# A change to a kernel

A Trainium2 kernel in raw Bass. Each change is traced through the code before it is run; then its result is given, and at the end why.

## The inputs

From the reference program:

~~~python
kernel_name = 'mk_conv_preact_d4_conv_nchw512_r2_907f02'
~~~

The reference program's inputs, by name, type and shape:

~~~text
x: float32 [16, 256, 32, 32]
L0_conv_w: float32 [256, 256]
L0_conv_bias: float32 [256]
L1_conv_w_v: float32 [32, 32, 8]
L1_conv_w1: float32 [16, 32, 8]
L1_conv_gn_gamma: float32 [128]
L1_conv_gn_beta: float32 [128]
L1_conv_w2: float32 [18, 16]
L1_conv_b2: float32 [18]
L2_conv_dw_w: float32 [256, 1, 3, 3]
L2_conv_dw_b: float32 [256]
L2_conv_bn1_g: float32 [256]
L2_conv_bn1_b: float32 [256]
L2_conv_bn1_m: float32 [256]
L2_conv_bn1_v: float32 [256]
L2_conv_pw_w: float32 [256, 256, 1, 1]
L2_conv_pw_b: float32 [256]
L2_conv_bn2_g: float32 [256]
L2_conv_bn2_b: float32 [256]
L2_conv_bn2_m: float32 [256]
L2_conv_bn2_v: float32 [256]
L3_conv_dw_w: float32 [256, 1, 3, 3]
L3_conv_dw_b: float32 [256]
L3_conv_ln_g: float32 [256]
L3_conv_ln_b: float32 [256]
L3_conv_off_w: float32 [256, 288]
L3_conv_off_b: float32 [288]
L3_conv_mask_w: float32 [256, 144]
L3_conv_mask_b: float32 [144]
L3_conv_in_w: float32 [256, 256]
L3_conv_in_b: float32 [256]
L3_conv_out_w: float32 [256, 256]
L3_conv_out_b: float32 [256]
~~~

## The kernel

This version passes the check below. Parts that the changes do not touch are left out, as marked.

~~~python
from contextlib import ExitStack
import concourse.bass as bass
import numpy as np
from concourse import mybir
F32 = mybir.dt.float32
I32 = mybir.dt.int32
ALU = mybir.AluOpType
ACT = mybir.ActivationFunctionType
AX = mybir.AxisListType
P = 128
B, C, H, W = 16, 256, 32, 32
K = C // P
N = H * W
HALF = N // 2
HR = H // 2
TILES = N // P
TR = P // W
GN_EPS, LN_EPS, BN_EPS = 1e-5, 1e-5, 1e-5
DW_THRESH, PW_THRESH = 4.0, 0.001
TAPS = 9
G = 16
CG = C // G
OM = G * 3 * TAPS
R = 4
D = 2 * R + 1
PADW = W + 2 * R
PADH = H + 2 * R
ROWF = PADW * CG
IMGR = TR + 2 * R
PIX = P
REACH = R
TAP = [(i, j) for i in range(D) for j in range(D) if abs(i - R) + abs(j - R) < 2 * R]
TAPS2 = len(TAP)
CH = 4
LEAD = 3
END = 1 << 30
STEP = {"gn0": -LEAD, "finish": 5}
for _name, _after, _steps in (("L0", "finish", 5), ("L1", "L0", 16), ("dyn", "L1", 9), ("L2", "dyn", 11),
                              ("pw", "L2", 9), ("L3", "pw", 4), ("ln", "L3", 11), ("om", "ln", 5), ("sparse", "om", 8)):
    STEP[_name] = STEP[_after] + _steps
def tap_of(step):
    if step <= 0:
        return step
    if step >= STEP["sparse"]:
        return TAPS2 + 1 + step - STEP["sparse"]
    return step * TAPS2 // STEP["sparse"]
COLS = {}
_at = 0
for _name, _n in (("q_bias", K), ("dw2_b", K), ("bn1_g", K), ("bn1_b", K), ("bn1_m", K), ("bn1_v", K),
                  ("pw_b", K), ("bn2_g", K), ("bn2_b", K), ("bn2_m", K), ("bn2_v", K), ("dw3_b", K),
                  ("ln_g", K), ("ln_b", K), ("out_b", K), ("t_gamma", 1), ("t_beta", 1),
                  ("dw2", K * TAPS), ("dw3", K * TAPS), ("b2", K * TAPS)):
    COLS[_name] = (_at, _n)
    _at += _n
NCOLS = _at
WTS = {}
_at = 0
for _name, _n in (("w0", C), ("wv", C), ("w1", P), ("pw", C), ("in_w", C), ("om_w", OM), ("out_w", C)):
    WTS[_name] = (_at, _n)
    _at += _n
NWTS = _at
CST = {}
_at = 0
for _name, _n in (("ident", P), ("group8", P), ("mean256", P), ("code", TILES * G), ("tap_code", TAPS),
                  ("group_of", TILES * G), ("row_of", TILES * G), ("tg_code", TILES * G), ("pixel_xy", 2),
                  ("middle", 2 * TAPS), ("reach", 2 * TAPS), ("minus_d", D),
                  ("grid", OM), ("half", 2), ("eps", 1)):
    CST[_name] = (_at, _n)
    _at += _n
NCST = _at
def build(nc, x_in, weights_in, w2x_in, cols_in, rows_in, consts_in, out, batches=B):
    ctx = ExitStack()
    with ctx:
        def sb(name, shape, dt=F32):
            return ctx.enter_context(nc.sbuf_tensor(name, shape, dt))
        def sem(name):
            return ctx.enter_context(nc.semaphore(name))
        def dram(name, shape):
            return nc.dram_tensor(name, shape, F32, kind="Internal").ap()
        img_dram = dram("img_dram", [G * PADH * PADW, CG])
        om_dram = dram("om_dram", [G, TILES, PIX, 3 * TAPS])
        samp_dram = dram("samp_dram", [G, TILES, PIX, CG])
        spb_dram = dram("spb_dram", [2, P, TILES * C])
        xmid_dram = dram("xmid_dram", [2, P, K * N])
        wts = sb("wts", [P, K, NWTS])
        w2x = sb("w2x", [P, K, TAPS, P])
        cols = sb("cols", [P, NCOLS])
        rows = sb("rows", [P, C + OM])
        cst = sb("cst", [P, NCST])
        x = sb("x", [P, K, N])
        xp = sb("xp", [P, K, H + 2, W + 2])
        qx = sb("qx", [P, K * (H + 2) * (W + 2)])
        work = sb("work", [P, 4 * N])
        big = sb("big", [P, TILES, C])
        keys = sb("keys", [P, TILES * G * TAPS])
        mout = sb("mout", [P, TILES * G * TAPS])
        img = sb("img", [P, IMGR * ROWF])
        tb = sb("tb", [P, PIX, 3 * TAPS])
        hatx = sb("hatx", [P, 3, TAPS, PIX])
        haty = sb("haty", [P, 2, TAPS, PIX])
        wy = sb("wy", [P, TAPS, PIX])
        prod = sb("prod", [P, 3, TAPS, PIX])
        tapped = sb("tapped", [P, 2, PIX * CG])
        samp = sb("samp", [P, PIX * CG])
        pacc = sb("pacc", [P, PIX * CG // 2])
        stats = sb("stats", [P, K, 2, 6])
        small = sb("small", [P, 64])
        rs = sb("rs", [P, 160])
        red = sb("red", [P, TILES * G])
        idx = sb("idx", [P, 2, CH], I32)
        fli = sb("fli", [P, 2 * CH], I32)
        gat = sb("gat", [P, CH, 2, 2 * CG])
        zeros = sb("zeros", [P, P])
        tick = sb("tick", [1, 64])
        pdone = sb("pdone", [1, 1])
        runs = sb("runs", [P, 6])
        runs_i = sb("runs_i", [1, 2], I32)
        q = qx[:, 0:K * N].rearrange("p (k n) -> p k n", k=K)
        xvp = qx[:, :].rearrange("p (k h w) -> p k h w", k=K, h=H + 2)
        flag = qx[:, 0:TILES * G * TAPS]
        junk = qx[:, TILES * G * TAPS:2 * TILES * G * TAPS]
        beyond = qx[:, 0:2 * TILES * G * TAPS].rearrange("p (a c m) -> p a c m", c=2, m=TAPS)
        acc = work[:, 0:K * N].rearrange("p (k n) -> p k n", k=K)
        tr = work[:, K * N:K * N + N]
        e = tr[:, 0:K * C].rearrange("p (k n) -> p k n", k=K)
        et = tr[:, K * C:2 * K * C].rearrange("p (k n) -> p k n", k=K)
        pwm = tr[:, 0:K * C].rearrange("p (k n) -> p k n", k=K)
        tmp = work[:, 3 * N:4 * N].rearrange("p (b n) -> p b n", b=2)
        om = work[:, 0:TILES * OM].rearrange("p (t m) -> p t m", t=TILES)
        spb = acc
        res = work[:, 2 * N:4 * N].rearrange("p (k n) -> p k n", k=K)
        qT = big
        tg = flag[:, 0:CH * TILES * G].rearrange("p (j a) -> p j a", j=CH)
        xflat = x[:, :, :].rearrange("p k n -> p (k n)")
        bigf = big[:, :, :].rearrange("p t c -> p (t c)")
        placed_at = [tapped[:, 0, :], tapped[:, 1, :], bigf, tapped[:, 0, :]]
        assert len(placed_at) == CH
        UP = PIX * CG // 2
        def cst_(name):
            a, n = CST[name]
            return cst[:, a:a + n]
        def col(name, i=0, n=1):
            return cols[:, COLS[name][0] + i:COLS[name][0] + i + n]
        def wt(name, k, a=0, n=None):
            s, m = WTS[name]
            return wts[:, k, s + a:s + a + (m if n is None else n)]
        ident = cst_("ident")
        ps = ctx.enter_context(nc.psum_tensor("ps", [P, 8, 512], F32))
        s_load = sem("s_weights_loaded")
        s_x = sem("s_x_loaded")
        s_zero = sem("s_border_zeroed")
        s_zeroed_dram = sem("s_dram_border_zeroed")
        s_vset = sem("s_vector_setup")
        s_gset = sem("s_pool_setup")
        s_v = sem("s_vector_chain")
        s_a = sem("s_scalar_chain")
        s_gstat = sem("s_channel_stats")
        s_gsum = sem("s_group_stats")
        s_var = sem("s_group_variance")
        s_rstd = sem("s_group_rstd")
        s_norm = sem("s_normed")
        s_q = sem("s_q_psum")
        s_qs = sem("s_q_sbuf")
        s_qt = sem("s_qT_psum")
        s_qta = sem("s_qT_sbuf")
        s_sc = sem("s_scores_psum")
        s_mx = sem("s_score_max")
        s_e = sem("s_exp_scores")
        s_et = sem("s_eT_psum")
        s_ets = sem("s_eT_sbuf")
        s_att = sem("s_attention_psum")
        s_x1 = sem("s_x_after_attention")
        s_t1 = sem("s_t_psum")
        s_tsc = sem("s_t_scale")
        s_tr = sem("s_t_relu")
        s_xv = sem("s_xv_psum")
        s_xvs = sem("s_xv_sbuf")
        s_xvz = sem("s_xv_border_zeroed")
        s_dw0 = sem("s_depthwise_first_tap")
        s_w = sem("s_kernel_psum")
        s_wu = sem("s_kernel_used")
        s_dw = sem("s_depthwise_done")
        s_h = sem("s_h_relu")
        s_pwm = sem("s_pruned_pointwise_weights")
        s_pw = sem("s_pointwise_psum")
        s_h2 = sem("s_h2_relu")
        s_xmid = sem("s_x_before_layer_3")
        s_xmidw = sem("s_x_before_layer_3_in_dram")
        s_flat = sem("s_normed_unbordered")
        s_xpr = sem("s_xproj_psum")
        s_xprs = sem("s_xproj_sbuf")
        s_imgw = sem("s_img_in_dram")
        s_dw3 = sem("s_depthwise3_done")
        s_mean = sem("s_ln_mean_psum")
        s_cent = sem("s_ln_centered")
        s_sq = sem("s_ln_squared")
        s_lvar = sem("s_ln_var_psum")
        s_sd = sem("s_ln_sd")
        s_xhat = sem("s_ln_normed")
        s_gelu = sem("s_gelu")
        s_om = sem("s_om_psum")
        s_oms = sem("s_om_sbuf")
        s_ctr = sem("s_offsets_centred")
        s_far = sem("s_offsets_beyond_reach")
        s_abs = sem("s_offsets_absolute")
        s_msub = sem("s_mask_minus_max")
        s_mexp = sem("s_mask_exp")
        s_omr = sem("s_om_final")
        s_omw = sem("s_om_in_dram")
        s_tb = sem("s_om_by_group_loaded")
        s_img = sem("s_img_by_group_loaded")
        s_flag = sem("s_sparse_flags")
        s_cnt = sem("s_sparse_counts")
        s_cntr = sem("s_sparse_count_max")
        s_runs = sem("s_sparse_runs")
        s_rv = sem("s_sparse_chain")
        s_wg = sem("s_sparse_weighed")
        s_idx = sem("s_sparse_indices")
        s_gat = sem("s_sparse_gathered")
        s_gd = sem("s_sparse_gather_done")
        s_sval = sem("s_sparse_sample")
        s_spsum = sem("s_sparse_sample_summed")
        s_spend = sem("s_sparse_sum_psum")
        s_spb = sem("s_sparse_sum_done")
        s_spbw = sem("s_sparse_sum_in_dram")
        s_hx = sem("s_hat_x")
        s_hy = sem("s_hat_y")
        s_wyd = sem("s_wy")
        s_prod = sem("s_hat_products")
        s_wd = sem("s_tap_weight_psum")
        s_tap = sem("s_tapped")
        s_psum = sem("s_tensor_sum")
        s_vacc = sem("s_vector_sum")
        s_pacc = sem("s_pool_sum")
        s_az = sem("s_sums_zeroed")
        s_samp = sem("s_sampled")
        s_sampw = sem("s_sampled_in_dram")
        s_back = sem("s_finish_loaded")
        s_mixed = sem("s_sparse_added")
        s_oT = sem("s_outT_psum")
        s_oTs = sem("s_outT_sbuf")
        s_fin = sem("s_out_psum")
        s_xdone = sem("s_x_final")
        s_stored = sem("s_x_stored")
        N_LOAD = 5
        N_BACK = TILES + 2
        block = ctx.enter_context(nc.Block())
        def bank(b, n=512, at=0):
            return ps[:, b, at:at + n]
        def rows_of(t3, k, half):
            return t3[:, k, 1 + half * HR:1 + (half + 1) * HR, 1:1 + W]
        def shifted(t3, k, i, j, r0=0, nr=H):
            return t3[:, k, r0 + i:r0 + i + nr, j:j + W]
        def wait(eng, semaphore, value):
            if not isinstance(value, int) or value > 0:
                eng.wait_ge(semaphore, value)
# ... lines 257 to 272 left out
            def body(n, f, m):
                stream = side(f, m)
                until = next(stream, END)
                for u in range(-LEAD, TAPS2 + 2):
                    window(n, u)
                    while tap_of(until) <= u:
                        until = next(stream, END)
                assert until == END
            def alone(f, m):
                for _ in side(f, m):
                    pass
# ... lines 284 to 291 left out
        def _(sp):
# ... lines 293 to 297 left out
            sp.wait_ge(s_zero, 1)
            sp.dma_start(img_dram.rearrange("(p n) c -> p (n c)", p=P), img[:, 0:G * PADH * PADW * CG // P])\
                .then_inc(s_zeroed_dram, 16)
            sp.wait_ge(s_zeroed_dram, 16)
            def load_x(f):
                wait(sp, s_xmidw, f * 16)
                sp.dma_start(x[:, :, :], x_in[bass.ds(f, 1)].rearrange("o (k p) n -> p (o k) n", p=P))\
                    .then_inc(s_x, 16)
# ... lines 306 to 323 left out
            def store_sparse(f):
                sp.wait_ge(s_spb, f + 1)
                sp.dma_start(spb_dram[bass.ds(f % 2, 1)].rearrange("o p n -> p (o n)"), bigf).then_inc(s_spbw, 16)
            def window_loads(n):
                sp.wait_ge(s_imgw, (n + 1) * 16 * TILES * TR)
                sp.wait_ge(s_omw, (n + 1) * 16 * TILES)
                wait(sp, s_samp, n * 2)
                sp.dma_start(tb[:, :, :].rearrange("p n m -> p (n m)"),
                             om_dram.rearrange("g t n m -> (g t) (n m)")).then_inc(s_tb, 16)
                gs = img_dram.rearrange("(g y x) c -> g (y x c)", g=G, y=PADH)
                for g in range(G):
                    src = bass.AP(gs.tensor, g * PADH * ROWF, [[TR * ROWF, TILES], [1, IMGR * ROWF]])
                    sp.dma_start(img[g * TILES:(g + 1) * TILES, :], src).then_inc(s_img, 16)
            def save_window(n):
                sp.wait_ge(s_samp, (n + 1) * 2)
                sp.dma_start(samp_dram.rearrange("g t n c -> (g t) (n c)"), samp[:, :]).then_inc(s_sampw, 16)
            def reload(m, last_front):
                sp.wait_ge(s_spbw, last_front * 16)
                sp.dma_start(work[:, 0:K * N], spb_dram[bass.ds(m % 2, 1)].rearrange("o p n -> p (o n)"))\
                    .then_inc(s_back, 16)
                sp.dma_start(work[:, 2 * N:4 * N], xmid_dram[bass.ds(m % 2, 1)].rearrange("o p n -> p (o n)"))\
                    .then_inc(s_back, 16)
                sp.wait_ge(s_sampw, (m + 1) * 16)
                for t in range(TILES):
                    sp.dma_start(big[:, t, :].rearrange("p (g c) -> p g c", g=G),
                                 samp_dram[:, t].rearrange("g n c -> n g c")).then_inc(s_back, 16)
            def store(m):
                sp.wait_ge(s_xdone, m + 1)
                sp.dma_start(out[bass.ds(m, 1)].rearrange("o (k p) n -> p (o k) n", p=P), res).then_inc(s_stored, 16)
            def body(n, f, m, more=True):
                if m is not None:
                    reload(m, n + 1)
                    store(m)
                if f is not None:
                    front(f, more)
                save_window(n)
                if f is not None:
                    window_loads(f)
                    store_sparse(f)
# ... lines 363 to 377 left out
        def _(pe):
            pe.wait_ge(s_load, 16 * N_LOAD)
            pe.wait_ge(s_zero, 6)
            pe.matmul(bank(4), zeros[:, :], cst[:, 0:512], start=True, stop=True).then_inc(s_spsum, CH)
            def group_stats(stat, c):
                pe.wait_ge(s_gstat, stat)
                pe.matmul(bank(7, c), cst_("group8"), small[:, 0:c], start=True, stop=True).then_inc(s_gsum, 1)
            def product(b, w, t, signal):
                for k in range(K):
                    mm = pe.matmul(bank(b), w(k), t(k), start=(k == 0), stop=(k == K - 1))
                mm.then_inc(signal, 1)
            def half_of(t3, h):
                return lambda k: t3[:, k, h * HALF:(h + 1) * HALF]
            def side(f, m):
# ... lines 392 to 395 left out
                if m is not None:
                    yield STEP["finish"] + 1
                    if f is not None:
                        pe.wait_ge(s_norm, f * 4 + 1)
                    pe.wait_ge(s_mixed, m + 1)
                    for k in range(K):
                        for t in range(TILES):
                            mm = pe.transpose(bank(4 + 2 * k + t // 4, P, t % 4 * P), big[:, t, k * P:(k + 1) * P], ident)
                        mm.then_inc(s_oT, 1)
                    yield STEP["finish"] + 3
                    pe.wait_ge(s_oTs, m * 4 + 4)
                    for j in range(4):
                        product(4 + j, lambda k: wt("out_w", k, j // 2 * P, P), half_of(q, j % 2), s_fin)
                        if j == 1:
                            yield STEP["finish"] + 4
                if f is None:
                    return
                yield STEP["L0"]
                pe.wait_ge(s_norm, f * 4 + 1)
                if m is not None:
                    pe.wait_ge(s_xdone, m + 1)
                for j in range(4):
                    product(4 + j, lambda k: wt("w0", k, j // 2 * P, P), lambda k: rows_of(xp, k, j % 2), s_q)
                    yield STEP["L0"] + 1 + j
                pe.wait_ge(s_qs, f * 4 + 4)
                for j in range(4):
# ... lines 422 to 424 left out
                    mm.then_inc(s_qt, 1)
                yield STEP["L0"] + 6
                pe.wait_ge(s_qta, f * 4 + 4)
                for k in range(K):
                    for t in range(TILES):
                        mm = pe.matmul(bank(4, C, k * C), qT[:, t, k * P:(k + 1) * P], qT[:, t, :],
                                       start=(t == 0), stop=(t == TILES - 1))
                        if t % 4 == 3 and (k, t) != (K - 1, TILES - 1):
                            yield STEP["L0"] + 7 + 2 * k + t // 4
                mm.then_inc(s_sc, 1)
                yield STEP["L0"] + 11
                pe.wait_ge(s_e, f * 2 + 2)
                for d in range(K):
                    for k in range(K):
                        mm = pe.transpose(bank(5, P, d * C + k * P), e[:, k, d * P:(d + 1) * P], ident)
                mm.then_inc(s_et, 1)
                yield STEP["L0"] + 13
                pe.wait_ge(s_ets, f + 1)
                for j in range(4):
                    product(4 + j, lambda d: et[:, d, j // 2 * P:(j // 2 + 1) * P], half_of(q, j % 2), s_att)
                    yield STEP["L0"] + 14 + j // 2
                yield STEP["L1"] + 1
                group_stats(f * 5 + 2, 4)
                yield STEP["L1"] + 4
                pe.wait_ge(s_norm, f * 4 + 2)
                for h in range(2):
                    product(4 + h, lambda k: wt("w1", k), lambda k: rows_of(xp, k, h), s_t1)
                for h in range(2):
                    yield STEP["L1"] + 5
                    product(6 + h, lambda k: wt("wv", k, 0, P), lambda k: rows_of(xp, k, h), s_xv)
                yield STEP["L1"] + 6
                pe.wait_ge(s_xvs, f * 4 + 2)
                group_stats(f * 5 + 3, 2)
                product(6, lambda k: wt("wv", k, P, P), lambda k: rows_of(xp, k, 0), s_xv)
                yield STEP["L1"] + 8
                pe.wait_ge(s_tr, f + 1)
                product(4, lambda k: wt("wv", k, P, P), lambda k: rows_of(xp, k, 1), s_xv)
                yield STEP["dyn"]
                pe.wait_ge(s_xvs, f * 4 + 4)
                for i in range(K * TAPS * 2):
# ... lines 465 to 469 left out
                    if i % 4 == 3:
                        yield STEP["dyn"] + i // 4 + 1
                yield STEP["L2"] + 1
                group_stats(f * 5 + 4, 4)
                yield STEP["pw"]
# ... lines 475 to 516 left out
                with pe.Fori(first, end) as it:
                    for j in range(CH):
                        pe.wait_ge(s_sval, it * CH + j + 1)
                        for b in range(4):
                            mm = pe.matmul(bank(4 + b), ident, placed_at[j][:, b * 512:(b + 1) * 512],
                                           start=False, stop=False, skip_group_check=True)
                        mm.then_inc(s_spsum, 1)
# ... lines 524 to 526 left out
            def window(n, u):
# ... lines 528 to 540 left out
                if 0 <= w < TAPS2 and not VLOW(w):
# ... lines 542 to 545 left out
                    for b in range(2):
                        mm = pe.matmul(bank(2 + b), ident, tapped[:, w % 2, b * 512:(b + 1) * 512],
                                       start=(k == 1), stop=(k == NPLOW), skip_group_check=True)
                    mm.then_inc(s_psum, 1)
            run(pe, side, window)
        @block.vector
        def _(ve):
# ... lines 553 to 555 left out
            vec.memset(gat[:, :, :, :], 0.0).then_inc(s_zero, 1)
            vec.memset(rs[:, :], 0.0).then_inc(s_zero, 1)
            vec.memset(zeros[:, :], 0.0).then_inc(s_zero, 1)
            vec.memset(pacc[:, :], 0.0).then_inc(s_zero, 1)
# ... lines 560 to 580 left out
            def side(f, m):
                chain = {"k": 0}
                def link(ins, alone=False):
                    chain["k"] += 1
                    ins.then_inc(s_v, 1)
                    if alone:
                        wait_apart(ve, s_v, f * VLINKS + chain["k"])
                    else:
                        ve.wait_ge(s_v, f * VLINKS + chain["k"])
# ... lines 590 to 609 left out
                def group_norm(stat, start):
                    yield from moments(lambda k, h: x[:, k, h * HALF:(h + 1) * HALF], K, stat, start)
# ... lines 612 to 629 left out
                if m is not None:
                    yield STEP["finish"]
                    ve.wait_ge(s_back, (m + 1) * 16 * N_BACK)
                    vec.tensor_tensor(bigf, bigf, work[:, 0:K * N], ALU.add).then_inc(s_mixed, 1)
                    for j in range(4):
                        yield STEP["finish"] + 4 + j // 2
                        ve.wait_ge(s_fin, m * 4 + j + 1)
                        o = res[:, j // 2, j % 2 * HALF:(j % 2 + 1) * HALF]
# ... lines 638 to 640 left out
                if f is None:
                    return
                yield STEP["L0"] + 10
                ve.wait_ge(s_sc, f + 1)
                vec.tensor_reduce(small[:, 32:34], bank(4).rearrange("p (m d) -> p m d", m=K), AX.X, ALU.max,
                                  negate=True).then_inc(s_mx, 1)
                yield STEP["L0"] + 12
                ve.wait_ge(s_e, f * 2 + 2)
                link(vec.reciprocal(small[:, 36:38], small[:, 34:36]))
                for j in range(4):
                    yield STEP["L0"] + 14 + j // 2
                    ve.wait_ge(s_att, f * 4 + j + 1)
                    o = x[:, j // 2, j % 2 * HALF:(j % 2 + 1) * HALF]
# ... lines 654 to 656 left out
                ve.wait_ge(s_x1, f + 1)
                yield STEP["L1"]
                yield from group_norm(f * 5 + 2, STEP["L1"])
                yield STEP["L1"] + 5
                ve.wait_ge(s_t1, f * 2 + 2)
                yield from moments(lambda k, h: bank(4 + h), 1, f * 5 + 3, STEP["L1"] + 5)
                yield STEP["L1"] + 8
                ve.wait_ge(s_rstd, f * 9 + 5)
                link(vec.tensor_tensor(small[:, 40:41], col("t_gamma"), small[:, 28:29], ALU.mult))
                link(vec.tensor_tensor(small[:, 42:43], small[:, 12:13], small[:, 40:41], ALU.mult))
                vec.tensor_tensor(small[:, 41:42], col("t_beta"), small[:, 42:43], ALU.subtract).then_inc(s_tsc, 1)
                yield STEP["dyn"]
                ve.wait_ge(s_xvz, f + 1)
                ve.wait_ge(s_xvs, f * 4 + 4)
                for i in range(K * TAPS * 2):
                    half, tap, h = i // (2 * TAPS), i // 2 % TAPS, i % 2
                    if i % 4 == 0:
                        yield STEP["dyn"] + i // 4 + 1
                    if i >= 2:
                        ve.wait_ge(s_v, f * VLINKS + chain["k"])
                    ve.wait_ge(s_w, f * 2 * K * TAPS + i + 1)
                    o = acc[:, half, h * HALF:(h + 1) * HALF]
                    t = o if tap == 0 else tmp[:, h, :]
                    vec.scalar_tensor_tensor(
                        out=t.rearrange("p (h w) -> p h w", w=W), in0=bank(4 + i % 4).rearrange("p (h w) -> p h w", w=W),
                        scalar=col("b2", half * TAPS + tap), in1=shifted(xvp, half, tap // 3, tap % 3, h * HR, HR),
                        op0=ALU.add, op1=ALU.mult).then_inc(s_wu, 1)
                    if h == 1 and tap > 0:
                        ve.wait_ge(s_wu, f * 2 * K * TAPS + i + 1)
                        o = acc[:, half, :]
                        chain["k"] += 1
                        vec.tensor_tensor(o, o, work[:, 3 * N:4 * N], ALU.add).then_inc(s_v, 1)
                yield STEP["dyn"] + 10
                ve.wait_ge(s_v, f * VLINKS + chain["k"])
                link(vec.tensor_tensor(xflat, xflat, work[:, 0:K * N], ALU.add))
                yield STEP["L2"]
                yield from group_norm(f * 5 + 4, STEP["L2"])
                yield STEP["L2"] + 4
                yield from depthwise(acc, "dw2", STEP["L2"] + 4, f * 4)
                yield STEP["pw"] - 1
                ve.wait_ge(s_h, f * 2 + 2)
                for k in range(K):
                    last = vec.tensor_reduce(small[:, 44 + k:45 + k], q[:, k, :], AX.X, ALU.max)
                link(last)
                link(vec.tensor_scalar(small[:, 46:48], small[:, 44:46], DW_THRESH, None, ALU.is_ge))
                for k in range(K):
                    vec.tensor_scalar(pwm[:, k, :], wt("pw", k), small[:, 46 + k:47 + k], None, ALU.mult)\
                        .then_inc(s_pwm, 1)
                yield STEP["pw"] + 3
                ve.wait_ge(s_h2, f * 4 + 4)
                for k in range(K):
                    last = vec.tensor_reduce(small[:, 48 + k:49 + k], acc[:, k, :], AX.X, ALU.max)
                link(last)
                link(vec.tensor_scalar(small[:, 50:52], small[:, 48:50], PW_THRESH, None, ALU.is_ge))
                for k in range(K):
                    last = vec.scalar_tensor_tensor(out=x[:, k, :], in0=acc[:, k, :], scalar=small[:, 50 + k:51 + k],
                                                    in1=x[:, k, :], op0=ALU.mult, op1=ALU.add)
                last.then_inc(s_xmid, 1)
                ve.wait_ge(s_xmid, f + 1)
                yield STEP["L3"]
                yield from group_norm(f * 5 + 5, STEP["L3"])
                yield STEP["L3"] + 4
                yield from depthwise(q, "dw3", STEP["L3"] + 4, f * 4 + 2)
                for t in range(TILES):
                    if t % 4 == 0:
                        yield STEP["L3"] + 8 + t // 4
                    if t % 2 == 0:
                        ve.wait_ge(s_xpr, f * 4 + t // 2 + 1)
                    vec.tensor_tensor(big[:, t, :], bank(4 + t // 2, C, t % 2 * C), rows[:, 0:C], ALU.add)\
                        .then_inc(s_xprs, 1)
                yield STEP["ln"] + 1
                ve.wait_ge(s_mean, f * 2 + 2)
                for k in range(K):
                    for h in range(2):
                        o = q[:, k, h * HALF:(h + 1) * HALF]
                        last = vec.tensor_tensor(o, o, bank(4 + h), ALU.subtract)
                    last.then_inc(s_cent, 1)
                yield STEP["ln"] + 4
                ve.wait_ge(s_sd, f * 2 + 2)
                link(vec.reciprocal(tr, tr))
                for k in range(K):
                    vec.tensor_tensor(q[:, k, :], q[:, k, :], tr, ALU.mult).then_inc(s_xhat, 1)
                for t in range(TILES):
                    yield STEP["om"] + (t + 1) // 2
                    ve.wait_ge(s_om, f * TILES + t + 1)
                    vec.tensor_tensor(om[:, t, :], bank(4 + t % 4, OM), rows[:, C:C + OM], ALU.add).then_inc(s_oms, 1)
                yield STEP["om"] + 5
                ve.wait_ge(s_oms, f * TILES + TILES)
                planes = om.rearrange("p t (g c m) -> p (t g) c m", g=G, c=3)
                tx, ty, mask = planes[:, :, 0, :], planes[:, :, 1, :], planes[:, :, 2, :]
                wide = red[:, :].rearrange("p (a o) -> p a o", o=1).broadcast_to([P, TILES * G, TAPS])
                link(vec.tensor_reduce(red[:, :], mask, AX.X, ALU.max))
                vec.tensor_tensor(mask, mask, wide, ALU.subtract).then_inc(s_msub, 1)
                by_tg = lambda ap: ap.rearrange("p (a m) -> p a m", m=TAPS)
                f3, m3, k3 = by_tg(flag), by_tg(mout[:, :]), by_tg(keys[:, :])
                yield STEP["om"] + 6
                ve.wait_ge(s_mexp, f + 1)
                link(vec.tensor_reduce(red[:, :], mask, AX.X, ALU.add))
                link(vec.reciprocal(red[:, :], red[:, :]))
                link(vec.tensor_tensor(mask, mask, wide, ALU.mult))
                yield STEP["om"] + 7
                ve.wait_ge(s_abs, f * 4 + 4)
                far = beyond[:, :, 0, :]
                link(vec.tensor_tensor(m3, m3, k3, ALU.min))
                ve.wait_ge(s_far, f * 2 + 2)
                link(vec.tensor_tensor(far, far, beyond[:, :, 1, :], ALU.max))
                link(vec.scalar_tensor_tensor(out=k3, in0=m3, scalar=float(1 - R), in1=far, op0=ALU.add, op1=ALU.max))
                vec.tensor_scalar(f3, k3, 0.0, None, ALU.is_gt).then_inc(s_flag, 1)
                ve.wait_ge(s_flag, f + 1)
                link(vec.tensor_tensor(m3, mask, f3, ALU.mult))
                vec.tensor_tensor(mask, mask, m3, ALU.subtract).then_inc(s_omr, 1)
                yield STEP["sparse"]
                link(vec.tensor_tensor(k3, cst_("code").rearrange("p (a o) -> p a o", o=1).broadcast_to(
                    [P, TILES * G, TAPS]), cst_("tap_code").rearrange("p (o m) -> p o m", o=1).broadcast_to(
                        [P, TILES * G, TAPS]), ALU.add))
                link(vec.tensor_tensor(k3, k3, f3, ALU.mult))
                ve.wait_ge(s_cntr, f + 1)
                link(vec.tensor_scalar(runs[:, 1:2], runs[:, 1:2], 1 / CH, 1 - 1 / (2 * CH), ALU.mult, ALU.add))
                link(vec.tensor_copy(fli[:, 0:1], runs[:, 1:2]))
                link(vec.tensor_copy(runs[:, 3:4], fli[:, 0:1]))
                link(vec.tensor_tensor(runs[:, 4:5], runs[:, 3:4], runs[:, 1:2], ALU.is_gt))
                link(vec.tensor_tensor(runs[:, 1:2], runs[:, 3:4], runs[:, 4:5], ALU.subtract))
                link(vec.tensor_scalar(runs[:, 1:2], runs[:, 1:2], 1.0, None, ALU.max))
                link(vec.tensor_tensor(runs[:, 1:2], runs[:, 2:3], runs[:, 1:2], ALU.add))
                vec.tensor_copy(runs_i[0:1, 0:1], runs[0:1, 2:3]).then_inc(s_runs, 1)
                vec.tensor_copy(runs_i[0:1, 1:2], runs[0:1, 1:2]).then_inc(s_runs, 1)
                ve.wait_ge(s_runs, f * 2 + 2)
                link(vec.tensor_copy(runs[:, 2:3], runs[:, 1:2]), alone=True)
                first = ve.value_load(runs_i[0:1, 0:1], min_val=0, max_val=1 << 20)
                end = ve.value_load(runs_i[0:1, 1:2], min_val=0, max_val=1 << 20)
                cells_of = lambda at, n: rs[:, at:at + n * CH].rearrange("p (c j) -> p c j", j=CH)
                top, key = rs[:, 0:8], rs[:, 0:CH]
                sel, pos, flr, up = cells_of(8, 5), cells_of(28, 2), cells_of(36, 2), cells_of(44, 2)
                lin, fx, my, w4 = rs[:, 52:56], cells_of(56, 2), cells_of(64, 2), cells_of(72, 4)
                val = rs[:, 88:152].rearrange("p (j c) -> p j c", c=CG)
                shifted_code, tgcode = rs[:, 152:156], rs[:, 156:160]
                def floor(dst, src, integer, larger, then):
                    then(vec.tensor_copy(integer, src))
                    then(vec.tensor_copy(dst, integer))
                    then(vec.tensor_tensor(larger, dst, src, ALU.is_gt))
                    then(vec.tensor_tensor(dst, dst, larger, ALU.subtract))
                def select(then):
                    then(vec.max(out=top, in_=keys[:, :]))
                    then(vec.tensor_scalar(key, key, 0.5, None, ALU.max))
                    then(vec.tensor_scalar(shifted_code, key, 1 / TAPS, (TAPS // 2) / TAPS + 0.5, ALU.mult, ALU.add))
                    floor(tgcode, shifted_code, fli[:, 0:CH], up[:, 0, :], then)
                    for j in range(CH):
                        last = vec.tensor_scalar(tg[:, j, :], cst_("tg_code"), tgcode[:, j:j + 1], None, ALU.is_equal)
                    then(last)
                    for j in range(CH):
                        for c, table in enumerate((tx, ty, m3)):
                            then(vec.scalar_tensor_tensor(out=by_tg(junk), in0=k3, scalar=key[:, j:j + 1], in1=table,
                                                          op0=ALU.is_equal, op1=ALU.mult, accum_out=sel[:, c, j:j + 1]))
                        for c, table in enumerate(("group_of", "row_of")):
                            then(vec.scalar_tensor_tensor(out=junk[:, 0:TILES * G], in0=tg[:, j, :], scalar=1.0,
                                                          in1=cst_(table), op0=ALU.mult, op1=ALU.mult,
                                                          accum_out=sel[:, 3 + c, j:j + 1]))
                    vec.tensor_scalar(pos[:, 0, :], sel[:, 0, :], cst_("pixel_xy")[:, 0:1], None, ALU.add)
                    then(vec.scalar_tensor_tensor(out=pos[:, 1, :], in0=sel[:, 1, :], scalar=cst_("pixel_xy")[:, 1:2],
                                                  in1=sel[:, 4, :], op0=ALU.add, op1=ALU.add))
                    then(vec.tensor_scalar(pos, pos, -2.0, float(H), ALU.max, ALU.min))
                    floor(flr, pos, fli[:, :].rearrange("p (c j) -> p c j", j=CH), up, then)
                    then(vec.scalar_tensor_tensor(out=lin, in0=flr[:, 1, :], scalar=float(PADW), in1=flr[:, 0, :],
                                                  op0=ALU.mult, op1=ALU.add))
                    then(vec.scalar_tensor_tensor(out=lin, in0=sel[:, 3, :], scalar=float(PADH * PADW), in1=lin,
                                                  op0=ALU.mult, op1=ALU.add))
                def ask():
                    for yk in range(2):
                        last = vec.tensor_scalar(idx[:, yk, :], lin, float(CG), float(((R + yk) * PADW + R) * CG), ALU.mult, ALU.add)
                    last.then_inc(s_idx, 1)
                def weights(then):
                    then(vec.tensor_tensor(up, pos, flr, ALU.subtract))
                    vec.tensor_copy(fx[:, 1, :], up[:, 0, :])
                    vec.tensor_scalar(fx[:, 0, :], up[:, 0, :], -1.0, 1.0, ALU.mult, ALU.add)
                    vec.tensor_tensor(my[:, 1, :], up[:, 1, :], sel[:, 2, :], ALU.mult)
                    then(vec.tensor_scalar(my[:, 0, :], up[:, 1, :], -1.0, 1.0, ALU.mult, ALU.add))
                    then(vec.tensor_tensor(my[:, 0, :], my[:, 0, :], sel[:, 2, :], ALU.mult))
                    for yk in range(2):
                        last = vec.tensor_tensor(w4[:, 2 * yk:2 * yk + 2, :], my[:, yk:yk + 1, :].broadcast_to([P, 2, CH]),
                                                 fx, ALU.mult)
                    then(last)
                def weigh(then):
                    for yk in range(2):
                        g = gat[:, :, yk, :].rearrange("p j (x c) -> p j x c", c=CG)
                        last = vec.tensor_tensor(g, g, w4[:, 2 * yk:2 * yk + 2, :].rearrange("p x (j o) -> p j x o", o=1)
                                                 .broadcast_to([P, CH, 2, CG]), ALU.mult)
                    then(last)
                    then(vec.tensor_reduce(val, gat[:, :, :, :].rearrange("p j y (x c) -> p j c (y x)", c=CG), AX.X, ALU.add))
                def place(it):
                    for j in range(CH):
                        ve.wait_ge(s_spsum, it * CH + CH + max(0, j - 2))
                        vec.tensor_tensor(placed_at[j].rearrange("p (a c) -> p a c", c=CG),
                                          tg[:, j, :].rearrange("p (a o) -> p a o", o=1).broadcast_to([P, TILES * G, CG]),
                                          val[:, j:j + 1, :].broadcast_to([P, TILES * G, CG]), ALU.mult).then_inc(s_sval, 1)
                def links_of(semaphore, passes, per):
                    k = [0]
                    def then(ins):
                        k[0] += 1
                        ins.then_inc(semaphore, 1)
                        ve.wait_ge(semaphore, passes * per + k[0])
                    return then
                ve.wait_ge(s_imgw, (f + 1) * 16 * TILES * TR)
                link(vec.tensor_copy(small[:, 60:61], runs[:, 1:2]), alone=True)
                with ve.Fori(first, end) as it:
                    then = links_of(s_rv, it, RLINKS)
                    select(then)
                    ask()
                    vec.scalar_tensor_tensor(out=keys[:, :], in0=keys[:, :], scalar=key[:, CH - 1:CH], in1=keys[:, :],
                                             op0=ALU.is_lt, op1=ALU.mult)
                    weights(then)
                    ve.wait_ge(s_gd, it + 1)
                    weigh(links_of(s_wg, it, 2))
                    place(it)
                    ve.wait_ge(s_sval, it * CH + CH)
                    vec.memset(small[0:1, 62:63], 0.0)
                assert chain["k"] == VLINKS, chain
            def window(n, u):
                at, w = n * TAPS2 + u, u - 1
                if u == -1:
                    ve.wait_ge(s_spend, n + 1)
                    ve.wait_ge(s_az, (n + 1) * 2)
                    ve.wait_ge(s_img, (n + 1) * 16 * G)
                    vec.memset(small[0:1, 61:62], 0.0)
                if 0 <= u < TAPS2:
                    dy, d = TAP[u]
                    if u >= 2:
                        for semaphore, whose, total in ((s_psum, PLOW, NPLOW), (s_vacc, VSUM, NVSUM), (s_pacc, PUP, NPUP)):
                            if whose(u - 2):
                                ve.wait_ge(semaphore, n * total + count(whose, u - 2))
                    ve.wait_ge(s_wd, at + 1)
                    wtap = bank(u % 2, PIX).rearrange("p (r x o) -> p r x o", r=TR, o=1).broadcast_to([P, TR, W, CG])
                    src = img[:, :].rearrange("p (y x) -> p y x", y=IMGR)[:, dy:dy + TR, d * CG:(d + W) * CG]\
                        .rearrange("p r (x c) -> p r x c", c=CG)
                    dst = tapped[:, u % 2, :].rearrange("p (r x c) -> p r x c", r=TR, c=CG)
                    vec.tensor_tensor(dst, wtap, src, ALU.mult).then_inc(s_tap, 1)
                if 0 <= w < TAPS2 and VSUM(w):
                    ve.wait_ge(s_tap, n * TAPS2 + w + 1)
                    if count(VSUM, w) > 1:
                        ve.wait_ge(s_vacc, n * NVSUM + count(VSUM, w) - 1)
                    a, z = 0 if VLOW(w) else UP, PIX * CG if VUP(w) else UP
                    vec.tensor_tensor(samp[:, a:z], samp[:, a:z], tapped[:, w % 2, a:z], ALU.add).then_inc(s_vacc, 1)
                if u == TAPS2 + 1:
                    ve.wait_ge(s_vacc, (n + 1) * NVSUM)
                    ve.wait_ge(s_psum, (n + 1) * NPLOW)
                    vec.tensor_tensor(samp[:, 0:UP], samp[:, 0:UP], ps[:, 2:4, :].rearrange("p b n -> p (b n)"), ALU.add)\
                        .then_inc(s_samp, 1)
                    ve.wait_ge(s_pacc, (n + 1) * NPUP)
                    vec.tensor_tensor(samp[:, UP:], samp[:, UP:], pacc[:, :], ALU.add).then_inc(s_samp, 1)
            run(ve, side, window)
        @block.scalar
        def _(ac):
# ... lines 908 to 910 left out
            def side(f, m):
                def group_norm(i, start):
                    yield start + 3
                    ac.wait_ge(s_rstd, f * 9 + (2, 4, 7, 9)[i])
                    for k in range(K):
                        last = act.activation(xp[:, k, 1:1 + H, 1:1 + W], x[:, k, :].rearrange("p (h w) -> p h w", h=H),
                                              ACT.Identity, bias=small[:, 54 + k:55 + k], scale=small[:, 28 + k:29 + k])
                    last.then_inc(s_norm, 1)
                def first_tap(dst, w, bias, i):
                    ac.wait_ge(s_norm, f * 4 + i)
                    for k in range(K):
                        act.activation(dst[:, k, :].rearrange("p (h w) -> p h w", h=H), shifted(xp, k, 0, 0), ACT.Identity,
                                       bias=0.0 if bias is None else col(bias, k), scale=col(w, k * TAPS)).then_inc(s_dw0, 1)
                if f is not None:
                    yield from group_norm(0, STEP["gn0"] - 1)
                if m is not None:
                    yield STEP["finish"] + 2
                    for j in range(4):
                        ac.wait_ge(s_oT, m * 2 + j // 2 + 1)
# ... lines 930 to 933 left out
                for j in range(4):
                    yield STEP["L0"] + 1 + j
                    ac.wait_ge(s_q, f * 4 + j + 1)
                    act.activation(q[:, j // 2, j % 2 * HALF:(j % 2 + 1) * HALF], bank(4 + j), ACT.Identity,
                                   bias=col("q_bias", j // 2)).then_inc(s_qs, 1)
                yield STEP["L0"] + 5
                wait(ac, s_spbw, f * 16)
                wait(ac, s_omw, f * 16 * TILES)
                for j in range(4):
                    ac.wait_ge(s_qt, f * 4 + j + 1)
                    act.activation(qT[:, 2 * j:2 * j + 2, :].rearrange("p t c -> p (t c)"), bank(4 + j), ACT.Copy)\
                        .then_inc(s_qta, 1)
                yield STEP["L0"] + 10
                if m is not None:
                    ac.wait_ge(s_stored, (m + 1) * 16)
                ac.wait_ge(s_mx, f + 1)
                for k in range(K):
                    act.activation(e[:, k, :], bank(4, C, k * C), ACT.Exp, bias=small[:, 32 + k:33 + k],
                                   accum_out=small[:, 34 + k:35 + k]).then_inc(s_e, 1)
                yield STEP["L0"] + 12
                ac.wait_ge(s_et, f + 1)
                act.activation(et[:, :, :].rearrange("p k n -> p (k n)"), bank(5), ACT.Copy).then_inc(s_ets, 1)
                yield from group_norm(1, STEP["L1"])
                yield STEP["L1"] + 6
                ac.wait_ge(s_xvz, f + 1)
                def keep_xv(j, b):
                    ac.wait_ge(s_xv, f * 4 + j + 1)
                    act.activation(rows_of(xvp, j // 2, j % 2), bank(b).rearrange("p (h w) -> p h w", w=W),
                                   ACT.Copy).then_inc(s_xvs, 1)
                keep_xv(0, 6)
                keep_xv(1, 7)
                yield STEP["L1"] + 7
                keep_xv(2, 6)
                yield STEP["L1"] + 8
                ac.wait_ge(s_tsc, f + 1)
                act.activation(tr, ps[:, 4:6, :].rearrange("p b n -> p (b n)"), ACT.Relu, bias=small[:, 41:42],
                               scale=small[:, 40:41]).then_inc(s_tr, 1)
                yield STEP["dyn"]
                keep_xv(3, 4)
                yield from group_norm(2, STEP["L2"])
                first_tap(acc, "dw2", None, 3)
                yield STEP["pw"] - 2
# ... lines 976 to 1017 left out
            def window(n, u):
# ... lines 1019 to 1044 left out
                if u == -1:
                    ac.wait_ge(s_spend, n + 1)
                    act.activation(bigf, ps[:, 4:8, :].rearrange("p b n -> p (b n)"), ACT.Copy).then_inc(s_spb, 1)
            run(ac, side, window)
        @block.gpsimd
        def _(po):
# ... lines 1051 to 1057 left out
            def side(f, m):
                if f is None:
                    return
                def rstd(stat, c):
                    done = f * 9 + {1: 0, 2: 2, 3: 4, 4: 5, 5: 7}[stat]
                    po.wait_ge(s_var, f * 5 + stat)
                    pool.tensor_tensor(small[:, 28:28 + c], small[:, 24:24 + c], cst_("half")[:, 0:c], ALU.pow)\
                        .then_inc(s_rstd, 1)
                    if stat != 3:
                        po.wait_ge(s_rstd, done + 1)
                        pool.tensor_tensor(small[:, 54:54 + c], small[:, 52:52 + c], small[:, 28:28 + c], ALU.mult)\
                            .then_inc(s_rstd, 1)
                yield STEP["gn0"] + 2
                rstd(1, K)
                yield STEP["L1"]
                wait_apart(po, s_x1, f + 1)
                pool.memset(qx[:, :], 0.0).then_inc(s_xvz, 1)
                yield STEP["L1"] + 2
                rstd(2, K)
                yield STEP["L1"] + 7
                rstd(3, 1)
                yield STEP["L2"] + 2
                rstd(4, K)
                yield STEP["L3"] + 2
# ... lines 1082 to 1103 left out
                with po.Fori(first, end) as it:
                    wait_apart(po, s_idx, it + 1)
                    pairs = img_dram.rearrange("n (c o) -> (n c) o", o=1)
                    for j in range(CH):
                        for yk in range(2):
                            pool.indirect_dma_start(
                                out=gat[:, j, yk, :], out_offset=None, in_=pairs,
                                in_offset=bass.IndirectOffsetOnAxis(ap=idx[:, yk, j:j + 1], axis=0)).then_inc(s_gat, 16)
                    po.wait_ge(s_gat, 16 * 2 * CH)
                    pool.memset(pdone[:, :], 0.0).then_inc(s_gd, 1)
                    po.inc_swdge_sem([s_gat], [16 * 2 * CH], mode="sub")
                    po.wait_ge(s_gd, it + 1)
            def window(n, u):
# ... lines 1117 to 1139 left out
                if 0 <= w < TAPS2 and PUP(w):
# ... lines 1141 to 1144 left out
                    else:
                        po.wait_ge(s_pacc, k - 1)
                    pool.tensor_tensor(pacc[:, :], pacc[:, :], tapped[:, w % 2, UP:], ALU.add).then_inc(s_pacc, 1)
            run(po, side, window)
VLINKS = 102
RLINKS = 40
def span(d):
    near = [g for g in range(3) if max(-R, g - 1 - REACH) <= d <= min(R, g - 1 + REACH)]
    return slice(near[0], near[-1] + 1)
def points_of(u):
    dy, d = TAP[u]
    return [i * 3 + j for i in range(3)[span(d - R)] for j in range(3)[span(dy - R)]]
def heavy(u):
    return any(tap_of(a) <= u < tap_of(z) for a, z in (
        (STEP["dyn"] + 1, STEP["L2"] - 1), (STEP["L2"] + 4, STEP["L2"] + 8), (STEP["L3"] + 4, STEP["L3"] + 8)))
def VLOW(u):
    return u % 2 == 1 and not heavy(u)
def VUP(u):
    return u % 2 == 0 and not heavy(u)
def PLOW(u):
    return not VLOW(u)
def PUP(u):
    return not VUP(u)
def VSUM(u):
    return VLOW(u) or VUP(u)
def count(whose, u):
    return sum(bool(whose(i)) for i in range(u + 1))
NPLOW, NPUP, NVSUM = (count(whose, TAPS2 - 1) for whose in (PLOW, PUP, VSUM))
def consts():
    out = np.zeros((P, NCST), np.float32)
    def put(name, value):
        a, n = CST[name]
        out[:, a:a + n] = value
# ... lines 1178 to 1200 left out
PERMS = ((0, 1, 2, 3, 4, 5, 6, 7), (3, 0, 1, 2, 5, 6, 7, 4), (2, 3, 0, 1, 6, 7, 4, 5), (1, 2, 3, 0, 7, 4, 5, 6),
         (4, 5, 6, 7, 0, 1, 2, 3), (5, 6, 7, 4, 3, 0, 1, 2), (6, 7, 4, 5, 2, 3, 0, 1), (7, 4, 5, 6, 1, 2, 3, 0))
def tap_perms():
    a = np.arange(TAPS).reshape(3, 3)
    turned = [a, np.rot90(a, 1), np.rot90(a, 2), np.rot90(a, 3),
              np.rot90(a.T, 3), np.rot90(a.T, 2), np.rot90(a.T, 1), a.T]
    return np.stack([t.reshape(-1) for t in turned])
def lay_out(inp):
    a = {k: np.asarray(v) for k, v in inp.items()}
    def chunks(w):
        return w.reshape(K, P, -1)
    def d4(w):
        perms = np.array(PERMS)
        full = w[:, :, perms]
        return full.transpose(1, 3, 0, 2).reshape(w.shape[1] * 8, w.shape[0] * 8)
# ... lines 1216 to 1229 left out
    b2 = np.tile(b2.transpose(1, 0, 2).reshape(8, K * TAPS), (P // 8, 1))
    def two(v):
        return v.reshape(K, P).T
    def taps(w):
        return w.reshape(K, P, TAPS).transpose(1, 0, 2).reshape(P, K * TAPS)
# ... lines 1235 to 1243 left out
    rows = np.tile(np.concatenate([a["L3_conv_in_b"], om_b])[None], (P, 1))
# ... lines 1245 to 1247 left out
def kernel(**inputs):
    import concourse.bacc as bacc
    from concourse.bass_utils import run_bass_kernel_spmd as run
    arrays = lay_out(inputs)
    nc = bacc.Bacc("TRN2", target_bir_lowering=False, num_devices=1)
    args = {k: nc.dram_tensor(k, v.shape, F32, kind="ExternalInput").ap() for k, v in arrays.items()}
    out = nc.dram_tensor("out", (B, C, N), F32, kind="ExternalOutput").ap()
    build(nc, out=out, **args)
    r = run(nc, [arrays], core_ids=[0])
    return r.results[0]["out"].reshape(B, C, H, W)
~~~

## The check

Each version is built for the chip and then run in the instruction-level simulator with its race detector on. The run must end, and the outputs must be finite and agree with the reference within bounds. A version can fail by a data race, a semaphore race, a deadlock, NaN or inf, wrong values, a read of memory that it has not written, or a refusal by the build. The simulator fills memory that was never written with NaN and refuses most reads of bytes that still belong to an earlier tile.

## Change 1, to the kernel above

~~~diff
--- before.py
+++ after.py
@@ -31,7 +31,7 @@
 REACH = R
 TAP = [(i, j) for i in range(D) for j in range(D) if abs(i - R) + abs(j - R) < 2 * R]
 TAPS2 = len(TAP)
-CH = 4
+CH = 3
 LEAD = 3
 END = 1 << 30
 STEP = {"gn0": -LEAD, "finish": 5}
@@ -133,7 +133,7 @@
         tg = flag[:, 0:CH * TILES * G].rearrange("p (j a) -> p j a", j=CH)
         xflat = x[:, :, :].rearrange("p k n -> p (k n)")
         bigf = big[:, :, :].rearrange("p t c -> p (t c)")
-        placed_at = [tapped[:, 0, :], tapped[:, 1, :], bigf, tapped[:, 0, :]]
+        placed_at = [tapped[:, 0, :], tapped[:, 1, :], bigf]
         assert len(placed_at) == CH
         UP = PIX * CG // 2
         def cst_(name):
@@ -787,9 +787,9 @@
                 cells_of = lambda at, n: rs[:, at:at + n * CH].rearrange("p (c j) -> p c j", j=CH)
                 top, key = rs[:, 0:8], rs[:, 0:CH]
                 sel, pos, flr, up = cells_of(8, 5), cells_of(28, 2), cells_of(36, 2), cells_of(44, 2)
-                lin, fx, my, w4 = rs[:, 52:56], cells_of(56, 2), cells_of(64, 2), cells_of(72, 4)
-                val = rs[:, 88:152].rearrange("p (j c) -> p j c", c=CG)
-                shifted_code, tgcode = rs[:, 152:156], rs[:, 156:160]
+                lin, fx, my, w4 = rs[:, 52:52 + CH], cells_of(56, 2), cells_of(64, 2), cells_of(72, 4)
+                val = rs[:, 88:88 + CH * CG].rearrange("p (j c) -> p j c", c=CG)
+                shifted_code, tgcode = rs[:, 152:152 + CH], rs[:, 156:156 + CH]
                 def floor(dst, src, integer, larger, then):
                     then(vec.tensor_copy(integer, src))
                     then(vec.tensor_copy(dst, integer))
~~~

### Trace

1. Hunks in order.
   - `CH = 4` becomes 3. It sizes `idx`, `fli`, `gat`, `tg`, `placed_at` and the loops over `j`. It also enters the arithmetic on `s_spsum`, `s_sval`, `s_gat` and the round count.
   - `placed_at` loses its fourth entry, `tapped[:, 0, :]`.
   - `lin`, `val`, `shifted_code` and `tgcode` are now sliced from `rs` by `CH`, at unchanged offsets 52, 88, 152 and 156.

2. Shapes.
   - `sel` is `rs[8:23]`, `pos` 28:34, `flr` 36:42, `up` 44:50, `lin` 52:55, `fx` 56:62, `my` 64:70, `w4` 72:84, `val` 88:136, `shifted_code` 152:155 and `tgcode` 156:159.
   - Nothing overlaps. `top` stays eight wide in `rs[0:8]`, and `key` is `rs[0:3]`.
   - `fli` is [P,6], so the view `p (c j)` with j=3 gives 2x3, equal to `flr`. `val` is 48 wide, viewed as 3x16, which matches the reduce output of `gat` [P,3,2,32].
   - All allocations shrink and `assert len(placed_at) == CH` holds. The shapes close.

3. Round count. `runs[:, 1:2]` becomes count/3 + 5/6, then is floored.
   - Count 1 gives 1.167, so 1. Count 3 gives 1.833, so 1. Count 4 gives 2.167, so 2. This is a correct ceiling.
   - The following `ALU.max` with 1.0 makes every batch run at least one pass. `end` is then kept in `runs[:, 2:3]`, so the counter `it` continues across batches.

4. Do three keys per pass retire properly? `keys` is multiplied by `is_lt key[:, CH - 1:CH]`, which is the third largest. Keys one to three drop out and the fourth stays for the next pass. This closes.

5. Buffer handshake with PE.
   - The setup matmul does `.then_inc(s_spsum, CH)`, giving 3. Vector in pass 0 waits for 3 at j=0, 1 and 2, because `max(0, j - 2)` is 0.
   - PE waits `s_sval` >= `it * CH + j + 1` and adds one per j. After pass 0 `s_spsum` is 6, and pass 1 needs 3+3=6.
   - Each buffer is now used once per pass, so the vanished reuse of `tapped[:, 0, :]` needs no wait. Lines 524 to 526 are left out and are not judged.

6. Gather handshake. There are 3x2 indirect DMAs at 16 each, 96 in all. The wait is `16 * 2 * CH` = 96 and the subtraction is 96, so it closes. `s_gd` counts one per pass and `s_idx` one per pass; both match `it + 1`.

7. The chain on `s_rv` is built by `then = links_of(s_rv, it, RLINKS)`. Each link increments by one and waits `passes * per + k[0]`. Does the link total per pass still equal `RLINKS = 40`?
   - `select`, before the loop over j: `vec.max` 1, `key` max 1, `shifted_code` 1, first `floor` 4, `then(last)` for `tg` 1. That is 8.
   - The loop over j: three for `tx, ty, m3` and two for `group_of, row_of`, so 5 per j.
   - After it: `pos[:, 1, :]` 1, clip 1, second `floor` 4, `lin` 2. That is 8.
   - `weights`: `up` 1, `my[:, 0, :]` twice 2, `w4` 1. That is 4.
   - The total is 20 + 5*CH. With CH=4 it is 40, exactly `RLINKS`. With CH=3 it is 35. The literal `RLINKS = 40` is outside the diff.

8. Running it.
   - Pass `it` = 0: waits are 1 to 35 and increments reach 35. The pass completes, since `ask` uses `s_idx` and `weigh` uses `s_wg` with its own total of 2 links per pass, which is independent of CH.
   - Pass `it` = 1: `vec.max` raises `s_rv` to 36, then Vector executes `ve.wait_ge(semaphore, 1 * 40 + 1)`, that is 41. The only increments of `s_rv` in the printed code come from this chain, which is stopped behind that wait. Five are missing and nobody supplies them.
   - A later pass would be no better, because the deficit grows by 5 each time.

9. Is `it` = 1 always reached? Batch 0 runs at least pass 0. If it has more than three sparse cells on some partition, pass 1 follows within it. Otherwise batch 1 begins with `first` at least 1, and `batches=B` is 16. Some pass with `it` >= 1 is therefore certain whatever the data.

10. Does anything fail before that? `VLINKS` counts only `link` calls, none of which loops over CH, so the assertion on 102 is untouched. In pass 0 every link waits for its own increment, so the ordering between dependent Vector instructions is as strong as before. `tg` is [P,3,128] within `flag`, written after `k3` has consumed `f3`. No earlier race or unwritten read shows in the printed lines.

11. Weighing. The slices, round count, PE handshake and gather handshake all scale with CH. The per-pass link constant does not. Vector should stop in pass 1 waiting for 41 at value 36. PE would then wait on `s_sval`, Pool on `s_idx`, and the rest behind them. This is certain on every schedule, so the forecast is a hang.

Verdict before the run: it deadlocks (chance of passing: 2 in 100).

### Result

The version deadlocked.

~~~text
DeadlockException: Deadlock detected!
simulate(): machine quiescent with 35 timeline(s) still parked — deadlock:
  core 0 I-10436: parked on SemWait { wait: SyncWait { sync_type: semaphore, id: 169, ant_name: Some("s_sparse_indices"), wait_mode: sem_ge_reg, wait_value: None, wait_reg: Some("Pool_tmp_10433") }, receive_overhead_ns: 35 }
  core 0 I-134: parked on SemWait { wait: SyncWait { sync_type: semaphore, id: 175, ant_name: Some("s_sparse_sum_done"), wait_mode: sem_ge_imm, wait_value: Some(1), wait_reg: None }, receive_overhead_ns: 0 }
  core 0 I-4864: parked on SemWait { wait: SyncWait { sync_type: semaphore, id: 167, ant_name: Some("s_sparse_chain"), wait_mode: sem_ge_reg, wait_value: None, wait_reg: Some("DVE_tmp_4861") }, receive_overhead_ns: 7 }
  core 0 I-743: parked on SemWait { wait: SyncWait { sync_type: semaphore, id: 172, ant_name: Some("s_sparse_sample"), wait_mode: sem_ge_reg, wait_value: None, wait_reg: Some("PE_tmp_740") }, receive_overhead_ns: 29 }
  core 0 I-8769: parked on SemWait { wait: SyncWait { sync_type: semaphore, id: 174, ant_name: Some("s_sparse_sum_psum"), wait_mode: sem_ge_imm, wait_value: Some(1), wait_reg: None }, receive_overhead_ns: 8 }
[cut]
~~~

## Trying a fix

Steps 7 and 8 found this: Vector is the timeline parked on `s_sparse_chain`, its target held in `DVE_tmp_4861`. With `CH = 3` a pass makes 35 links, while `RLINKS = 40` still spaces the targets. The constant must follow `CH`. The message is cut after five timelines.

~~~diff
--- before.py
+++ after.py
@@ -1148,5 +1148,5 @@
             run(po, side, window)
 VLINKS = 102
-RLINKS = 40
+RLINKS = 20 + 5 * CH
 def span(d):
     near = [g for g in range(3) if max(-R, g - 1 - REACH) <= d <= min(R, g - 1 + REACH)]
~~~

`RLINKS` becomes 35, so pass 1 starts at target 36, which its first link supplies, and later passes and batches follow on. `weigh` keeps its two links on `s_wg`, and the printed waits on `s_spsum`, `s_sval` and `s_gat` already scale with `CH`. No allocation grows. The remaining risk is a count in a left-out line that still assumes four samples per pass; later passes run for the first time here. Chance of passing: 88 in 100.

The patched version passed the check.

The pass confirms that the per-pass count was the only fault the check met. It does not confirm the patched version on a chip, where it was not run. `20 + 5 * CH` gives 35 here and 40 at `CH = 4`. The patch cures the fault, keeps all of the change and adds no wait. The forecast's doubt about left-out lines did not come true in this run.

## Why change 1 failed

Each pass must add exactly `RLINKS` to `s_rv`, because `links_of` sets its targets at `passes * per + k[0]`. The literal 40 protected these lines only while `20 + 5 * CH` was also 40. A chip would hang as well, since no increment could meet the wait. The Trainium skill's page on debugging hangs lists unsatisfiable semaphore waits as a cause.

The trace in hindsight. The forecast was right. Step 7 decided it by recounting the links, and step 8 gave the stop at 36 against 41. Both recount correctly, and the pass of the patched version bears out step 7's total.
Step 2 is false in "All allocations shrink": of the printed buffers only `idx`, `fli` and `gat` are sized by `CH`, while `rs` stays at 160 columns. The conclusion on space is unaffected.
Step 10 is false in "`VLINKS` counts only `link` calls": the loop under `dyn` also raises the count directly with `chain["k"] += 1`. That loop does not depend on `CH` either, so the assertion on 102 is still untouched.
The first result bears out step 11's list of parked engines. The waits for value 1 on `s_sparse_sum_psum` and `s_sparse_sum_done` place the stop in batch 0, so of step 9's two cases a second pass within that batch is the likely one.
Step 8's start at `it` = 0 rests on the initial value of `runs[:, 2:3]`, which is left out. Step 5 rightly left lines 524 to 526 unjudged.

To carry over. When a change alters a chunk size that a Python loop unrolls inside a runtime loop, recount the semaphore increments of one pass and compare them with the literal multiplier in the waits, even where that literal is outside the diff.
